# A change to a kernel

A Trainium2 kernel in Tile for eight cores. Each change is traced through the code before it is run; then its result is given, and at the end why.

## The inputs

From the reference program:

~~~python
kernel_name = 'mk_macaron_d1_jaxref_r4_376ae8'
~~~

The reference program's inputs, by name, type and shape, before any split over the cores:

~~~text
L0_attn_x: bfloat16 [4, 2048, 256]
L0_attn_Wk: bfloat16 [256, 256]
L0_attn_Wv: bfloat16 [256, 256]
L0_attn_Wr: bfloat16 [256, 256]
L0_attn_Wo: bfloat16 [256, 256]
L0_attn_time_decay: bfloat16 [256]
L0_attn_time_first: bfloat16 [256]
L0_attn_mixer_scale: bfloat16 [256]
L0_attn_Wfc: bfloat16 [1024, 256]
L0_attn_Wmlp: bfloat16 [256, 1024]
L0_attn_mlp_scale: bfloat16 [256]
L0_ffn_Wq: bfloat16 [256, 256]
L0_ffn_bq: bfloat16 [256]
L0_ffn_Wk: bfloat16 [256, 256]
L0_ffn_bk: bfloat16 [256]
L0_ffn_Wv: bfloat16 [256, 256]
L0_ffn_bv: bfloat16 [256]
L0_ffn_Wp: bfloat16 [256, 256]
L0_ffn_bp: bfloat16 [256]
L0_ffn_Wr: bfloat16 [15, 256]
L0_ffn_br: bfloat16 [15]
L0_ffn_Ws: bfloat16 [2, 256]
L0_ffn_bs: bfloat16 [2]
L0_ffn_temperature: bfloat16 [16, 1, 1]
L0_ffn_query_embedding: bfloat16 [16, 1, 16]
~~~

## The kernel

This version passes the check below. Parts that the changes do not touch are left out, as marked.

~~~python
import contextlib
import numpy as np
import concourse.bass as bass
from concourse import mybir
F32 = mybir.dt.float32
BF = mybir.dt.bfloat16
AF = mybir.ActivationFunctionType
OP = mybir.AluOpType
AX = mybir.AxisListType
ET = mybir.EngineType
GRP = [list(range(8))]
EPS = 1e-5
RMS_EPS = 1e-6
NB = 4
W = 256
LAT = 180.0
class Chain:
    def __init__(self, prio, gen=None):
        self.prio, self.gen, self.t, self.last, self.req = prio, gen, 0.0, "DVE", ("dve", 0)
class Sched:
    def __init__(self):
        self.clk = {"PE": 0.0, "ACT": 0.0, "DVE": 0.0}
        self.misc_q, self.lock, self.cur, self.gens = [0.0], None, Chain(0), []
        self.cols = 0.0
    def add(self, e, cost):
        c = self.cur
        start = max(self.clk[e], c.t + (LAT if c.last != e else (0.0 if e == "PE" else 50.0)))
        self.clk[e] = c.t = start + cost
        c.last = e
    def spawn(self, prio, gen, t=None):
        c = Chain(prio, gen)
        c.t = self.cur.t if t is None else t
        self.gens.append(c)
        self.gens.sort(key=lambda g: g.prio)
    def hold(self):
        self.lock = self.cur
    def free(self):
        self.misc_q, self.lock = [self.cur.t], None
# ... lines 39 to 52 left out
        old, self.cur = self.cur, c
# ... lines 54 to 63 left out
        self.cur = old
    def can(self, c, limit):
        t = self.start(c)
        if t is None:
            return False
        k = c.req[0]
        if k == "until":
            return True
        if k == "pe":
            return t + c.req[1] <= limit
        if k == "act":
            return t <= self.clk["ACT"] + 100
        return t <= max(self.clk["DVE"], self.clk["ACT"] - 700) + 100
    def fill(self, limit):
        go = True
        while go:
            go = False
            for c in list(self.gens):
                if self.can(c, limit):
                    self.step(c)
                    go = True
                    break
    def force(self):
        best = None
        for c in self.gens:
            t = self.start(c)
            if t is not None:
                t += 300.0 * min(c.prio, 10)
                if best is None or t < best[0]:
                    best = (t, c)
        assert best is not None, [(c.prio, c.req) for c in self.gens]
        self.step(best[1])
class Eng:
    def __init__(self, eng, name, st):
        self._e, self._n, self._st = eng, name, st
# ... lines 99 to 125 left out
def input_shard_spec():
    return {"L0_attn_x": (("core_a", "core_b"), None, None)}
def kernel(tc, ins, outs):
    nc = tc.nc
    out = outs[0]
    st = Sched()
    V, S, G, T = Eng(nc.vector, "DVE", st), Eng(nc.scalar, "ACT", st), nc.gpsimd, Eng(nc.tensor, "PE", st)
# ... lines 133 to 142 left out
    with es:
# ... lines 144 to 146 left out
        wk = es.enter_context(tc.sbuf_pool(name="wk", bufs=1))
        sm = es.enter_context(tc.sbuf_pool(name="sm", bufs=3))
        ptp = es.enter_context(tc.sbuf_pool(name="ptp", bufs=5))
        xch = es.enter_context(tc.sbuf_pool(name="xch", bufs=1))
        ps = es.enter_context(tc.psum_pool(name="ps", bufs=2))
        pacc = es.enter_context(tc.psum_pool(name="pacc", bufs=1))
        pm = es.enter_context(tc.psum_pool(name="pm", bufs=1))
        def misc(shape, dt=F32):
            return pm.tile(shape, dt, name="misc", tag="misc")
        identb = cst.tile([128, 128], BF, name="identb")
        nc.gpsimd.dma_start(out=identb[:], in_=ident_d[:, :])
        x_sb = [act.tile([128, 4, 256], BF, name=f"x_{b}") for b in range(NB)]
        def load_x(b, s):
            start = b * 512 + (par * 256 if s == 0 else (256 - par * 256))
            nc.sync.dma_start(
                out=x_sb[b][:, 2 * s:2 * s + 2, :],
                in_=x_in[0, bass.ds(start, 256), :].rearrange("(t p) d -> p t d", p=128),
            )
        def load_w(key, rows, cols, eng):
            p = min(128, rows)
            t = nat.tile([p, (rows + 127) // 128, cols], BF, name=f"n_{key}")
            eng.dma_start(out=t[:], in_=ins[key][:, :].rearrange("(c p) d -> p c d", p=p))
            return t
        def bcast(key, n, ap=None):
            t = cst.tile([128, n], BF, name=f"b_{key}")
            src = ap if ap is not None else ins[key][:]
            nc.gpsimd.dma_start(out=t[:], in_=src.partition_broadcast(128))
            return t
# ... lines 175 to 186 left out
        zT1 = [act.tile([128, 2, 512], BF, name=f"zT1_{b}") for b in range(NB)]
        qpad = act.tile([128, 2, 4, 4, 32], BF, name="qpad")
        V.memset(qpad[:], 0.0)
        wqT = cst.tile([128, 2, 256], BF, name="wqT")
        wvT = cst.tile([128, 2, 256], BF, name="wvT")
        wkT = cst.tile([128, 2, 256], BF, name="wkT")
        wp_n = load_w("L0_ffn_Wp", 256, 256, nc.sync)
        g_n = nat.tile([17, 1, 256], BF, name="g_n")
# ... lines 195 to 204 left out
        def new_kv(nm):
            o = KV()
            o.nm = nm
            o.kT = [[act.tile([128, 512], BF, name=f"kT{nm}_{g}_{b}") for b in range(NB)] for g in range(2)]
            o.v = [act.tile([128, 4, 16, 17], BF, name=f"v{nm}_{b}") for b in range(NB)]
            for b in range(NB):
                G.memset(o.v[b][:, :, :, 16:17], 1.0)
            o.qT = [None] * NB
            o.mT = [None] * NB
            return o
        kv1 = new_kv("a")
        kv2 = new_kv("b")
        bg_ = cst.tile([128, 17], BF, name="bg")
# ... lines 218 to 220 left out
        bph = cst.tile([128, 256], F32, name="bph")
        G.tensor_scalar(bph[:], bp_b[:], 0.5, 0.0, OP.mult, OP.add)
        def chan(key, nm):
            t = cst.tile([128, 2], BF, name=nm + "_h")
            nc.gpsimd.dma_start(out=t[:], in_=ins[key][:].rearrange("(c p) -> p c", p=128))
            return t
# ... lines 227 to 230 left out
        parf = cst.tile([128, 1], F32, name="parf")
        nc.sync.dma_start(out=parf[:], in_=par_d[bass.ds(pid, 1), :].rearrange("o p -> p o"))
        iot = cst.tile([128, W], F32, name="iot")
        iot_d = nc.inline_tensor(np.arange(W, dtype=np.float32)[None, :], name="iota_c")
        nc.gpsimd.dma_start(out=iot[:], in_=iot_d[0, :].partition_broadcast(128))
        part = [act.tile([128, 2, 2, 8, 17], F32, name=f"part{b}") for b in range(NB)]
        okt = cst.tile([128, 2, 8], F32, name="okt")
        G.memset(okt[:], 1.0)
        etd = cst.tile([128, 2], F32, name="etd")
        ew = cst.tile([128, 2], F32, name="ew")
        dec = cst.tile([128, 2], F32, name="dec")
        eu = cst.tile([128, 2], F32, name="eu")
        ewp = cst.tile([128, 2, W], F32, name="ewp")
        sp = cst.tile([128, 16], F32, name="sp")
        qesp = cst.tile([128, 2, 16, 16], F32, name="qesp")
        es.enter_context(tc.manual_schedule(engines={ET.PE, ET.Activation, ET.DVE}))
        done = set()
        A, D = ("act", 0), ("dve", 0)
        def P(c=430, dep=None):
            c = c * 0.62
            return ("pe", c) if dep is None else ("pe", c, dep)
        def now():
            return st.cur.t
        def until(*keys):
            return ("until", lambda: all(k in done for k in keys))
        def acquire(k):
            return ("until", lambda: k not in held)
        held = set()
        one1 = cst.tile([1, 128], BF, name="one1")
        V.memset(one1[:], 1.0)
        mhalf = cst.tile([128, 4], F32, name="mhalf")
        G.memset(mhalf[:], -0.5)
        ones = cst.tile([128, 128], BF, name="ones")
        G.memset(ones[:], 1.0)
        onec = cst.tile([128, 1], BF, name="onec")
        G.memset(onec[:], 1.0)
        def rsqrt_act(dst):
            S.activation(dst, dst, AF.Ln)
            S.activation(dst, dst, AF.Exp, scale=-0.5)
        def rsqrt_pool(dst, add):
            n = 1
            for d in dst.shape[1:]:
                n *= d
            if add:
                G.tensor_scalar(dst, dst, add, None, OP.add)
            nh = mhalf[:, 0:n] if len(dst.shape) == 2 else mhalf[:, 0:n].rearrange("p (a b) -> p a b", b=dst.shape[2])
            G.tensor_tensor(dst, dst, nh, OP.pow)
            st.cur.t, st.cur.last = st.cur.t + LAT + 165 * n + 100, "POOL"
        def stats(xt, ts, nm="b"):
            bs = sm.tile([128, 4, 6], F32, name="bst", tag="bst")
            mv = sm.tile([128, 4, 2], F32, name="bmv", tag="bmv" + nm)
            for t in ts:
                V.bn_stats(bs[:, t, :], xt[:, t, :])
            for t in ts:
                V.bn_aggr(mv[:, t, :], bs[:, t, :])
            return mv
        def apply_ln(xt, dst, mv, rs, ts):
            for t in ts:
                V.tensor_scalar(dst[:, t, :], xt[:, t, :], mv[:, t, 0:1], rs[:, t:t + 1], OP.subtract, OP.mult)
        def two(first, second, dep=None):
            yield P(430, dep)
            st.hold()
            first()
            yield P(430)
            second()
        def transp(src, dst, ts):
            n = len(ts)
            pt = misc([128, 2, n, 128], BF)
            for c in range(2):
                for i, t in enumerate(ts):
                    T.transpose(pt[:, c, i, :], src[:, t, c * 128:(c + 1) * 128], identb[:])
            V.tensor_copy(dst, pt[:].rearrange("p c t q -> p c (t q)"))
            st.free()
        def transp4(src, dst):
            pt = misc([128, 2, 4, 128], BF)
            for c in range(2):
                for t in range(4):
                    T.transpose(pt[:, c, t, :], src[:, t, c * 128:(c + 1) * 128], identb[:])
                if c == 0:
                    st.hold()
                    yield P()
            V.tensor_copy(dst, pt[:].rearrange("p c t q -> p c (t q)"))
            st.free()
        def k_mm(p, g, zT, c, lo, hi):
            T.matmul(p[:, lo:hi], lhsT=wkT[:, c, 128 * g:128 * g + 128], rhs=zT[:, c, lo:hi], start=(c == 0), stop=(c == 1))
        def k_proj(kv, b, g, zT, dep):
            yield P(430, dep)
            st.hold()
            p = misc([128, 512])
            k_mm(p, g, zT, 0, 0, 512)
            yield P()
            k_mm(p, g, zT, 1, 0, 512)
            V.tensor_copy(kv.kT[g][b][:], p[:])
            st.free()
            done.add((kv.nm, "k", b, g, 0))
            done.add((kv.nm, "k", b, g, 1))
        def v_proj(kv, b, t2, zT, dep=None):
# ... lines 328 to 344 left out
        def kv_steps(kv, b, zT, dep):
            yield from k_proj(kv, b, 0, zT, dep)
            yield from v_proj(kv, b, 0, zT, dep)
            yield from v_proj(kv, b, 1, zT, dep)
            yield from k_proj(kv, b, 1, zT, dep)
        def q_transp(dst, src):
            p = misc([128, 4, W], BF)
            for g in range(4):
                for t in range(2):
                    T.transpose(p[:, g, t * 128:(t + 1) * 128], src[:, t, g].rearrange("p j d -> p (j d)"), identb[:])
                if g == 1:
                    st.hold()
                    yield P()
            V.tensor_copy(dst, p[:])
            st.free()
        def put_q(qf):
            for e in range(2):
                V.tensor_tensor(
                    qpad[:].rearrange("p t (g e) j d -> p (t g) e j d", e=2)[:, :, e, :, 16 * e:16 * e + 16],
                    qf[:].rearrange("p t (g j e d) -> p (t g) j e d", j=4, e=2, d=16)[:, :, :, e, :],
                    qesp[:].rearrange("p t (g j e) d -> p (t g) j e d", j=4, e=2)[:, :, :, e, :], OP.add,
                )
        def q_steps(kv, b, zT, safe=False):
# ... lines 368 to 371 left out
            qf = wk.tile([128, 2, 256], F32, name="qf", tag="qf")
# ... lines 373 to 380 left out
            sq = wk.tile([128, 2, 256], F32, name="sq", tag="sq")
            V.tensor_tensor(sq[:], qf[:], qf[:], OP.mult)
            ss = sm.tile([128, 32], F32, name="ss", tag="ss")
# ... lines 384 to 397 left out
            kv.qT[b] = act.tile([128, 4, W], BF, name=f"qT{kv.nm}_{b}", tag=f"qT{b}")
            yield from q_transp(kv.qT[b][:], qpad)
            if safe:
                yield until(*[(kv.nm, "k", bb, g, s) for bb in range(NB) for g in range(2) for s in range(2)])
                mx = sm.tile([128, 2, 16, NB], F32, name="mx", tag="mx", bufs=1)
                for h in range(16):
                    g, j, e = h // 8, h % 8 // 2, h % 2
                    for t in range(2):
                        for bb in range(NB):
                            yield P()
                            p = misc([128, 512])
                            T.matmul(
                                p[:], lhsT=kv.qT[b][32 * j:32 * j + 32, 2 * g + e, t * 128:(t + 1) * 128],
                                rhs=kv.kT[g][bb][32 * j:32 * j + 32, :], start=True, stop=True,
                            )
                            V.tensor_reduce(mx[:, t, h, bb:bb + 1], p[:], axis=AX.X, op=OP.max)
                            st.free()
                yield D
                mr = sm.tile([128, 2, 16], F32, name="mr", tag="mr", bufs=1)
                V.tensor_reduce(mr[:], mx[:], axis=AX.X, op=OP.max)
                mpad = wk.tile([128, 2, 4, 4, 32], BF, name="mpad", tag="sq")
                V.memset(mpad[:], 0.0)
# ... lines 420 to 426 left out
                kv.mT[b] = wk.tile([128, 4, W], BF, name=f"mT{b}", tag=("x10", "x11", "y0", "y1")[b])
                yield from q_transp(kv.mT[b][:], mpad)
            held.discard("q")
            done.add((kv.nm, "q", b))
        def wtrans(nat_t, dst, o0, ic, n, p=128):
            pt = misc([128, n, p], BF)
            for o in range(n):
                T.transpose(pt[:, o, :], nat_t[:, o0 + o, ic * 128:(ic + 1) * 128], identb[0:p, 0:p])
            V.tensor_copy(dst, pt[:])
            st.free()
        def wtrans256(nat_t, dst4):
            pt = misc([128, 2, 2, 128], BF)
            for ic in range(2):
                for o in range(2):
                    T.transpose(pt[:, ic, o, :], nat_t[:, o, ic * 128:(ic + 1) * 128], identb[:])
            V.tensor_copy(dst4, pt[:])
            st.free()
        def o4(t):
            return t[:].rearrange("p c (o q) -> p c o q", o=2)
        part_used = {}
        def normalize(hdst, G2, src):
            rc = sm.tile([128, 2, 8], F32, name="rc", tag="rc")
            V.reciprocal(rc[:], src[:, :, :, 16])
            V.tensor_tensor(okt[:], okt[:], src[:, :, :, 16], OP.max)
            for q in range(2):
                V.tensor_tensor(
                    hdst[:, q, G2 * 128:(G2 + 1) * 128].rearrange("p (j d) -> p j d", d=16), src[:, q, :, 0:16],
                    rc[:, q, :].unsqueeze(2).to_broadcast([128, 8, 16]), OP.mult,
                )
            V.tensor_tensor(okt[:], okt[:], rc[:], OP.max)
        hts = {}
        def job(kv, qb, blocks):
            lastj = blocks[-1] == NB - 1
            def on_group(G2, acc):
                k = (kv.nm, qb, G2)
                pa = part[qb][:, G2]
                if k in part_used:
                    V.tensor_tensor(pa, acc, pa, OP.add)
                else:
                    V.tensor_copy(pa, acc)
                part_used[k] = 1
                acc_t[0] = st.cur.t
                if lastj:
                    st.spawn(-1, finish(G2))
            def finish(G2):
                yield D
                if (kv.nm, qb) not in hts:
                    hts[kv.nm, qb] = act.tile([128, 2, 256], BF, name=f"h{kv.nm}{qb}", tag=f"h{qb}")
                normalize(hts[kv.nm, qb], G2, part[qb][:, G2])
                done.add(("h" + kv.nm, qb, G2))
            keys = [(b, t) for b in blocks for t in range(4)]
            for G2 in range(2):
                for kt, (b, t) in enumerate(keys):
                    for j in range(4):
                        yield (kv, qb, G2, b, t, j, kt == 0 and j == 0, kt == len(keys) - 1 and j == 3, on_group)
        att = Chain(0)
        def ensure(keys):
            for r in keys:
                guard = 0
                while r not in done:
                    st.force()
                    guard += 1
                    assert guard < 20000, r
        def emit_qk(ch, shift):
            for (kv, qb, G2, b, t, j, first, last, fn) in ch:
                ensure([(kv.nm, "q", qb), (kv.nm, "k", b, G2, t // 2)])
            att.t, att.last = max(att.t, st.clk["PE"]), "PE"
            sc = ps.tile([128, 3, 512], F32, name="sc", tag="sc")
            for i, (kv, qb, G2, b, t, j, first, last, fn) in enumerate(ch):
                nc.tensor.matmul(
                    sc[:, i, :], lhsT=kv.kT[G2][b][32 * j:32 * j + 32, t * 128:(t + 1) * 128],
                    rhs=kv.qT[qb][32 * j:32 * j + 32, 2 * G2:2 * G2 + 2, :].rearrange("p e q -> p (e q)"),
                    start=True, stop=not shift,
                )
                if shift:
                    nc.tensor.matmul(
                        sc[:, i, :], lhsT=ones[32 * j:32 * j + 1, :],
                        rhs=kv.mT[qb][32 * j:32 * j + 1, 2 * G2:2 * G2 + 2, :].rearrange("p e q -> p (e q)"),
                        start=False, stop=True,
                    )
            st.clk["PE"] = max(st.clk["PE"], st.clk["ACT"] + LAT) + 390
            return sc, st.clk["PE"]
        cur = [None]
        acc_t = [0.0]
        live = [False]
        def new_acc():
            cur[0] = pacc.tile([128, 512], F32, name="acc", tag="acc")
        def keep_warm(n, start=False):
            for i in range(n):
                nc.tensor.matmul(cur[0][:, 272:512], lhsT=identb[:], rhs=wqT[:].rearrange("p c d -> p (c d)")[:, 0:240], start=start and i == 0, stop=False, skip_group_check=True)
                st.clk["PE"] += 126
                st.cols += 240
        def emit_av(items):
            for i, pt, (kv, qb, G2, b, t, j, first, last, fn) in items:
                ensure([(kv.nm, "v", b, t // 2)])
                if first:
                    st.clk["PE"] = max(st.clk["PE"], acc_t[0] + LAT)
                    new_acc()
                acc = cur[0][:, 0:272].rearrange("p (q h d) -> p q h d", q=2, h=8)
                live[0] = not last
                for gg in range(2):
                    h = 2 * j + gg
                    for q in range(2):
                        nc.tensor.matmul(
                            acc[:, q, h, :], lhsT=pt[:, i, gg * W + q * 128:gg * W + (q + 1) * 128],
                            rhs=kv.v[b][:, t, 8 * G2 + h, :],
                            start=(first and gg == 0 and q == 0), stop=(last and gg == 1 and q == 1),
                            skip_group_check=True,
                        )
                st.clk["PE"] += 120
                if last:
                    old, st.cur = st.cur, att
                    att.t, att.last = st.clk["PE"], "PE"
                    fn(G2, acc)
                    st.cur = old
        def run_stream(items, shift=False):
            chs = [items[i:i + 3] for i in range(0, len(items), 3)]
            scs = {0: emit_qk(chs[0], shift)}
            if len(chs) > 1:
                scs[1] = emit_qk(chs[1], shift)
            todo = []
            if not shift:
                new_acc()
                keep_warm(8, True)
                live[0] = True
            due = 0.0
            for c in range(len(chs)):
                n = len(chs[c])
                pt = ptp.tile([128, 3, 512], BF, name="pt", tag="pt")
                sc, ready = scs.pop(c)
                nc.scalar.activation(pt[:, 0:n, :], sc[:, 0:n, :], AF.Exp)
                st.clk["ACT"] = max(st.clk["ACT"], ready + LAT) + 51 + 427 * n
                if c + 2 < len(chs):
                    scs[c + 2] = emit_qk(chs[c + 2], shift)
                todo += [(i, pt, it) for i, it in enumerate(chs[c])]
                cut = len(todo)
                for k in range(1, len(todo)):
                    if todo[k][2][6] and c + 1 < len(chs):
                        cut = k
                        break
                if todo[0][2][6] and len(todo) <= 6 and c + 1 < len(chs) and acc_t[0] + LAT > st.clk["PE"] + 50:
                    cut = 0
                emit_av(todo[:cut])
                todo = todo[cut:]
                st.cols = 0.0
                limit = st.clk["ACT"] + 1331 + SLACK
                st.fill(limit)
                due = min(2400.0, due + WARM + (1200 if c % 6 == 5 else 0) - st.cols)
                if ("kv2", NB - 1) not in done and not shift and live[0] and due > 0:
                    n = min(int(due / 240 + 0.5), int((limit - st.clk["PE"]) / 126) + (2 if due > 1300 else 0))
                    keep_warm(max(0, n))
                    due -= 240 * max(0, n)
                due = max(due, 0.0)
        SLACK = 450
        WARM = 760
        sp_t = sm.tile([128, 16], F32, name="tabs", bufs=1)
        bst = sm.tile([128, 4, 6], F32, name="bst_r", bufs=1)
        mv0 = sm.tile([128, 4, 2], F32, name="bmv_r", bufs=1)
        rs0 = sm.tile([128, 4], F32, name="lrs_r", bufs=1)
        z0 = wk.tile([128, 4, 256], BF, name="z", tag="z")
        xa = x_sb[0]
        ra = ps.tile([128, 3, 1024], BF, name="sc", tag="sc")
        def wbank(k, nat_t):
            v = ra[:, k, 0:512].rearrange("p (c o q) -> p c o q", c=2, o=2)
            for ic in range(2):
                for o in range(2):
                    T.transpose(v[:, ic, o, :], nat_t[:, o, ic * 128:(ic + 1) * 128], identb[:])
            return v
        def bn(ts):
            for t in ts:
                V.bn_stats(bst[:, t, :], xa[:, t, :])
            for t in ts:
                V.bn_aggr(mv0[:, t, :], bst[:, t, :])
            V.tensor_scalar(rs0[:, ts[0]:ts[0] + 2], mv0[:, ts[0]:ts[0] + 2, 1], EPS, None, OP.add)
# ... lines 601 to 617 left out
        qb0 = pacc.tile([128, 2, 256], F32, name="acc", tag="acc")
# ... lines 619 to 622 left out
        sq = wk.tile([128, 2, 256], F32, name="sq", tag="sq")
# ... lines 624 to 632 left out
        ss = sm.tile([128, 32], F32, name="ss", tag="ss")
# ... lines 634 to 643 left out
        qf = wk.tile([128, 2, 256], F32, name="qf", tag="qf")
# ... lines 645 to 648 left out
        def kbank(g):
            p = ps.tile([128, 3, 512], F32, name="sc", tag="sc")[:, 0, :]
            for c in range(2):
                k_mm(p, g, zT1[0], c, 0, 512)
            S.activation(kv1.kT[g][0][:], p, AF.Copy)
            done.add(("a", "k", 0, g, 0))
            done.add(("a", "k", 0, g, 1))
# ... lines 656 to 659 left out
        kv1.qT[0] = act.tile([128, 4, W], BF, name="qTa_0", tag="qT0")
        def qt_half(hf, bank, evac):
            for i in range(2):
                for t in range(2):
                    T.transpose(bank[:, i, t * 128:(t + 1) * 128], qpad[:, t, 2 * hf + i].rearrange("p j d -> p (j d)"), identb[:])
            evac(kv1.qT[0][:, 2 * hf:2 * hf + 2, :], bank[:])
        qt_half(0, pacc.tile([128, 2, W], BF, name="acc", tag="acc"), V.tensor_copy)
# ... lines 667 to 673 left out
        def ln_all():
            for b in range(1, NB):
# ... lines 676 to 678 left out
                rs = sm.tile([128, 4], F32, name="lrs", tag="lrsk")
# ... lines 680 to 682 left out
                z = wk.tile([128, 4, 256], BF, name="z", tag="z")
# ... lines 684 to 688 left out
        def kv1_block(b):
            yield until(("zT1", b), "blk0")
            yield from kv_steps(kv1, b, zT1[b], zt1_t[b])
        wpT = cst.tile([128, 2, 256], BF, name="wpT")
        wgT = cst.tile([128, 2, 17], BF, name="wgT")
        w2k = cst.tile([128, 2, 256], BF, name="w2k")
        w2v = cst.tile([128, 2, 256], BF, name="w2v")
        w2r = cst.tile([128, 2, 256], BF, name="w2r")
        w2o = cst.tile([128, 2, 256], BF, name="w2o")
        wfc = cst.tile([128, 2, 1024], BF, name="wfc")
        wml = cst.tile([128, 8, 256], BF, name="wml")
        ms = cst.tile([128, 2], F32, name="ms")
        mls = cst.tile([128, 2], F32, name="mls")
        netd = cst.tile([128, 2], F32, name="netd")
        def q1_block(b):
            yield until(("zT1", b))
            st.cur.t = zt1_t[b]
            yield from q_steps(kv1, b, zT1[b])
        def weights():
            yield until(*[("a", "k", b, 1, 1) for b in range(NB)])
            yield P(430)
            wtrans256(wp_n, o4(wpT))
            for ic in range(2):
                yield P(100)
                wtrans(g_n, wgT[:, ic, :].unsqueeze(1), 0, ic, 1, 17)
            yield A
            S.activation(etd[:], td_h[:], AF.Exp)
            S.activation(eu[:], tf_h[:], AF.Exp)
            yield D
            V.tensor_scalar(netd[:], etd[:], -1.0, None, OP.mult)
            V.tensor_copy(ms[:], ms_h[:])
            V.tensor_copy(mls[:], mls_h[:])
            for o in range(2):
                V.tensor_scalar(w2o_n[:, o, :], w2o_n[:, o, :], ms[:, o:o + 1], None, OP.mult)
            yield A
            S.activation(ew[:], etd[:], AF.Exp, scale=-1.0)
            S.activation(dec[:], etd[:], AF.Exp, scale=-float(W))
            for c in range(2):
                S.activation(ewp[:, c, :], iot[:], AF.Exp, scale=netd[:, c:c + 1])
            w_t = now()
            for n_, d in ((w2k_n, w2k), (w2v_n, w2v), (w2r_n, w2r), (w2o_n, w2o)):
                yield P(430, w_t)
                wtrans256(n_, o4(d))
            for ic in range(2):
                for hf in range(2):
                    yield P(430, w_t)
                    wtrans(wfc_n, wfc[:, ic, 512 * hf:512 * hf + 512].rearrange("p (o q) -> p o q", o=4), 4 * hf, ic, 4)
            yield D
            for o in range(2):
                V.tensor_scalar(wml_n[:, o, :], wml_n[:, o, :], mls[:, o:o + 1], None, OP.mult)
            for o in range(2):
                for hf in range(2):
                    yield P()
                    pt = misc([128, 4, 128], BF)
                    for i in range(4):
                        ic = 4 * hf + i
                        T.transpose(pt[:, i, :], wml_n[:, o, ic * 128:(ic + 1) * 128], identb[:])
                    V.tensor_copy(wml[:, 4 * hf:4 * hf + 4, o * 128:(o + 1) * 128], pt[:])
                    st.free()
            done.add("w")
        def ffn_post(hb, res, dst, nm):
            yield P(430)
            hT = wk.tile([128, 2, W], BF, name="hT", tag="hT" + nm)
            transp(hb, hT[:], range(2))
            yield P(60)
            gp = misc([128, 2, 17])
            for q in range(2):
                for c in range(2):
                    T.matmul(gp[:, q, :], lhsT=hT[:, c, q * 128:(q + 1) * 128], rhs=wgT[:, c, :], start=(c == 0), stop=(c == 1))
            lg = sm.tile([128, 2, 20], F32, name="lg", tag="lg" + nm, bufs=1)
            V.tensor_tensor(lg[:, :, 0:17], gp[:], bg_[:].unsqueeze(1).to_broadcast([128, 2, 17]), OP.add)
            st.free()
            top = sm.tile([128, 2, 8], F32, name="top", tag="top")
            for q in range(2):
                V.max(top[:, q, :], lg[:, q, 0:15])
            smx = sm.tile([128, 2, 1], F32, name="smx", tag="smx")
            V.tensor_tensor(smx[:], lg[:, :, 15:16], lg[:, :, 16:17], OP.max)
            V.tensor_tensor(lg[:, :, 17:20], top[:, :, 0:3], top[:, :, 0:1].to_broadcast([128, 2, 3]), OP.subtract)
            V.tensor_tensor(lg[:, :, 15:17], lg[:, :, 15:17], smx[:].to_broadcast([128, 2, 2]), OP.subtract)
            V.tensor_tensor(lg[:, :, 0:15], lg[:, :, 0:15], top[:, :, 0:1].to_broadcast([128, 2, 15]), OP.subtract)
            yield A
            S.activation(lg[:], lg[:], AF.Exp)
            yield D
            sums = sm.tile([128, 3, 2], F32, name="sums", tag="sums")
            V.tensor_reduce(sums[:, 0, :], lg[:, :, 0:15], axis=AX.X, op=OP.add)
            V.tensor_reduce(sums[:, 1, :], lg[:, :, 15:17], axis=AX.X, op=OP.add)
            V.tensor_reduce(sums[:, 2, :], lg[:, :, 17:20], axis=AX.X, op=OP.add)
            rc = sm.tile([128, 2, 2], F32, name="grc", tag="grc")
            V.reciprocal(rc[:], sums[:, 0:2, :])
            gt = sm.tile([128, 2], F32, name="gt", tag="gt")
            V.tensor_tensor(gt[:], sums[:, 2, :], rc[:, 0, :], OP.mult)
            V.scalar_tensor_tensor(gt[:], gt[:], 3.0, lg[:, :, 16], OP.mult, OP.mult)
            V.tensor_tensor(gt[:], gt[:], lg[:, :, 15], OP.add)
            V.tensor_tensor(gt[:], gt[:], rc[:, 1, :], OP.mult)
            yield P()
            st.hold()
            p = misc([128, 2, 256])
            for q in range(2):
                if q:
                    yield P()
                for c in range(2):
                    T.matmul(p[:, q, :], lhsT=hT[:, c, q * 128:(q + 1) * 128], rhs=wpT[:, c, :], start=(c == 0), stop=(c == 1))
            for q in range(2):
                V.scalar_tensor_tensor(dst[:, q, :], p[:, q, :], gt[:, q:q + 1], res[:, q, :], OP.mult, OP.add)
            st.free()
        def allgather(mine, every, pat, stream):
            with tc.collective(replica_groups=GRP, shared_outs=[every[:]], sems=1, stream=stream) as cc:
                (recv,) = cc.sems
                cc.remote_dma_broadcast_einops(every[:], mine, remote_sem=recv, repeat=pat)
                cc.wait_inc(recv, 16, acquire=[every[:]])
        chain = {"C": None}
        x2rs = {}
        def mid(b, safe=False):
            nb = str(b % 2)
            yield until(("ha", b, 0), ("ha", b, 1), "w")
            yield until(*([("mid", b - 2)] if b >= 2 else []))
            xr = wk.tile([128, 2, 256], F32, name="xr", tag="y" + nb)
            G.tensor_tensor(xr[:], x_sb[b][:, 0:2, :], bph[:].unsqueeze(1).to_broadcast([128, 2, 256]), OP.add)
            x1 = wk.tile([128, 2, 256], F32, name="x1", tag="x1" + nb)
            yield from ffn_post(hts["a", b], xr, x1, nb)
            mv = stats(x1, range(2), nb)
            rr = sm.tile([128, 2, 2], F32, name="rr", tag="rr")
# ... lines 811 to 814 left out
            nrm = wk.tile([128, 2, 256], BF, name="nrm", tag="nrm" + nb)
            y = wk.tile([128, 2, 256], F32, name="y", tag="y" + nb)
            for t in range(2):
                V.tensor_scalar(nrm[:, t, :], x1[:, t, :], mv[:, t, 0:1], rr[:, 1, t:t + 1], OP.subtract, OP.mult)
            yield P(430)
            nT = wk.tile([128, 2, W], BF, name="nT", tag="nT" + nb)
            transp(nrm, nT[:], range(2))
            n_t = now()
            def proj(w, dep):
                yield P(430, dep)
                st.hold()
                p = misc([128, 2, W])
                for c in range(2):
                    if c:
                        yield P()
                    for ic in range(2):
                        T.matmul(p[:, c, :], lhsT=w[:, ic, c * 128:(c + 1) * 128], rhs=nT[:, ic, :], start=(ic == 0), stop=(ic == 1))
                return p
            kS = wk.tile([128, 2, W], F32, name="kS", tag="kS" + nb)
            p = yield from proj(w2k, n_t)
            V.tensor_copy(kS[:], p[:])
            st.free()
            kvv = wk.tile([128, 2, W], F32, name="kvv", tag="kvv" + nb)
# ... lines 838 to 840 left out
            stt = wk.tile([128, 2, W + 1], F32, name="stt", tag="stt" + nb)
            E = sm.tile([128, 2], F32, name="E", tag="E")
# ... lines 843 to 846 left out
            Eg = xch.tile([128, 8, 2], F32, name=f"Eg{b}", tag=f"Eg{b}")
# ... lines 848 to 853 left out
            sg = wk.tile([128, 2, W], F32, name="sg", tag="kS" + nb)
# ... lines 855 to 865 left out
            Ep = sm.tile([128, 2], F32, name="Ep", tag="Ep")
            V.tensor_copy(Ep[:], Eg[:, bass.ds(peer, 1), :].rearrange("p o f -> p (o f)"))
            df = sm.tile([128, 2], F32, name="df", tag="df")
            V.tensor_tensor(df[:], Ep[:], E[:], OP.subtract)
            Ee = sm.tile([128, 2], F32, name="Ee", tag="Ee")
            V.scalar_tensor_tensor(Ee[:], df[:], parf[:, 0:1], E[:], OP.mult, OP.add)
            mids = sm.tile([128, 2], F32, name="mids", tag="mids")
            init = sm.tile([128, 2], F32, name="init", tag="init")
            C = chain["C"]
# ... lines 875 to 882 left out
            rw = wk.tile([128, 2, W], BF, name="rw", tag="rw" + nb)
# ... lines 884 to 886 left out
            nC = cst.tile([128, 2], F32, name=f"C{b}", tag=f"C{b}")
            Eo = sm.tile([128, 2], F32, name="Eo", tag="Eo")
# ... lines 889 to 904 left out
            r2 = sm.tile([128, 2], F32, name="r2", tag="r2")
# ... lines 906 to 909 left out
            n2 = wk.tile([128, 2, 256], BF, name="n2", tag="nrm" + nb)
# ... lines 911 to 913 left out
            n2T = wk.tile([128, 2, W], BF, name="n2T", tag="nT" + nb)
# ... lines 915 to 919 left out
            h2 = wk.tile([128, 8, W], BF, name="h2", tag="h2")
            for m2 in range(4):
# ... lines 922 to 930 left out
                hu = wk.tile([128, 2, W], BF, name="hu", tag="hu", bufs=2)
                V.tensor_copy(hu[:], p[:])
                st.free()
                hl = wk.tile([128, 2, W], BF, name="hl", tag="hl")
                V.scalar_tensor_tensor(hl[:], hu[:], 0.5, hu[:], OP.mult, OP.max)
                V.tensor_tensor(h2[:, 2 * m2:2 * m2 + 2, :], hl[:], hl[:], OP.mult)
            x2 = wk.tile([128, 2, 256], F32, name="x2", tag="kvv" + nb)
            h_t = now()
            for q in range(2):
                for hh in range(4):
                    yield P()
                    if q == 0 and hh == 0:
                        st.hold()
                        p = misc([128, 2, 256])
                    for m in range(2 * hh, 2 * hh + 2):
                        T.matmul(p[:, q, :], lhsT=h2[:, m, q * 128:(q + 1) * 128], rhs=wml[:, m, :], start=(m == 0), stop=(m == 7))
# ... lines 947 to 950 left out
            rs = sm.tile([128, 4], F32, name="lrs", tag="lrs")
            V.tensor_scalar(rs[:, 0:2], mv[:, 0:2, 1], EPS, None, OP.add)
            if b % 2 == 0:
                x2rs[b // 2] = nat.tile([128, 4, 256], F32, name=f"x2r{b}", tag=("n_L0_attn_Wfc", "n_L0_attn_Wmlp")[b // 2])
            x2r = x2rs[b // 2][:, 2 * (b % 2):2 * (b % 2) + 2, :]
            G.tensor_tensor(x2r, x2[:], bph[:].unsqueeze(1).to_broadcast([128, 2, 256]), OP.add)
            rsqrt_pool(rs[:, 0:2], 0.0)
            yield D
            z2 = wk.tile([128, 2, 256], BF, name="z2", tag="nrm" + nb)
            apply_ln(x2, z2, mv, rs, (0, 1))
            yield until(*([("kv2", b - 2)] if b >= 2 else []))
            yield P(430)
            zT = act.tile([128, 2, 512], BF, name=f"zT2_{b}", tag="zT2", bufs=2)
            transp(z2, zT[:, :, 0:W], range(2))
            zm = wk.tile([128, 2 * W], BF, name="zm", tag="zm" + nb)
            V.tensor_copy(zm[:].rearrange("p (c n) -> p c n", c=2), zT[:, :, 0:W])
            zg = xch.tile([128, 8, 2 * W], BF, name=f"zg{b}", tag="g", bufs=2)
            allgather(zm[:], zg, "R p f -> S p R f", "z")
            done.add(("mid", b))
            st.spawn((25, 35, 39, 49)[b], kv2_block(b, zT, zg, st.cur.t + 7000, safe))
        def kv2_block(b, zT, zg, tz, safe):
            if not safe:
                yield from q_steps(kv2, b, zT)
            st.cur.t = max(st.cur.t, tz)
            yield D
            V.tensor_copy(zT[:, :, W:2 * W], zg[:, bass.ds(peer, 1), :].rearrange("p o (c n) -> p (o c) n", c=2))
            yield from kv_steps(kv2, b, zT, now())
            done.add(("kv2", b))
            if safe:
                V.tensor_copy(zT1[b][:, :, 0:W], zT[:, :, 0:W])
        def post(b, final=False):
            yield until(("hb", b, 0), ("hb", b, 1))
            o = wk.tile([128, 514], BF, name="o", tag="o")
            x2r = x2rs[b // 2][:, 2 * (b % 2):2 * (b % 2) + 2, :]
            yield from ffn_post(hts["b", b], x2r, o[:, 0:512].rearrange("p (t d) -> p t d", t=2), "0")
            if final:
                okm = sm.tile([128, 1], F32, name="okm", bufs=1)
                V.tensor_reduce(okm[:], okt[:].rearrange("p a b -> p (a b)"), axis=AX.X, op=OP.max)
                V.tensor_scalar(o[:, 512:513], okm[:], 1e30, None, OP.is_le)
                V.memset(o[:, 513:514], 0.0)
            n = 514 if final else 512
            og = xch.tile([128, 8, n], BF, name=f"og{b}", tag="g", bufs=2)
            allgather(o[:, 0:n], og, "R p f -> S p R f", "o")
            for r in range(8):
                row = b * 512 + (r % 2) * 256
                nc.sync.dma_start(
                    out=out[r // 2, row:row + 256, :].rearrange("(t p) d -> p t d", p=128),
                    in_=og[:, r, 0:512].rearrange("p (t d) -> p t d", t=2),
                )
            if final:
                fin["og"] = og
        fin = {}
        def drain():
            while st.gens:
                st.force()
        st.spawn(1, ln_all())
        for b in range(1, NB):
            st.spawn(1 + b, kv1_block(b))
            st.spawn((0, 6, 15, 18)[b], q1_block(b))
        st.spawn(7, weights())
        for b in range(NB):
            st.spawn(10 + 10 * b, mid(b))
            st.spawn(60, post(b, b == NB - 1))
        items = []
        for bl in ([0], [1], [2], [3]):
            items += job(kv1, 0, bl)
        for qb in range(1, NB):
            items += job(kv1, qb, range(NB))
        for qb, bl in ((0, [0]), (1, [0]), (0, [1]), (1, [1]), (2, [0, 1]), (0, [2]), (1, [2]), (2, [2]), (3, [0, 1, 2]), (0, [3]), (1, [3]), (2, [3]), (3, [3])):
            items += job(kv2, qb, bl)
        run_stream(items)
        drain()
        og = fin["og"]
        okr = sm.tile([128, 1], F32, name="okr", bufs=1)
        V.tensor_reduce(okr[:], og[:, :, 512], axis=AX.X, op=OP.min)
        okb = sm.tile([128, 1], BF, name="okb", bufs=1)
        V.tensor_copy(okb[:], okr[:])
        pk = misc([1, 1])
        T.matmul(pk[:], lhsT=okb[:], rhs=onec[:], start=True, stop=True)
        bad = sm.tile([1, 1], mybir.dt.int32, name="bad", bufs=1)
        V.tensor_scalar(bad[:], pk[:], 127.5, None, OP.is_lt)
        st.free()
        rv = nc.values_load(bad[0:1, 0:1], min_val=0, max_val=1)
        with tc.If(rv != 0, preferred_fallthrough_block=False):
            keep = {k for k in done if k in ("w",) or k[0] in ("a", "zT1") and k[1] != "q"}
            done.clear()
            done.update(keep)
            part_used.clear()
            hts.clear()
            x2rs.clear()
            for b in range(NB):
                st.spawn(0, q_steps(kv1, b, zT1[b], True))
                drain()
            items = []
            for b in range(NB):
                items += job(kv1, b, range(NB))
            run_stream(items, True)
            for b in range(NB):
                st.spawn(0, mid(b, True))
                drain()
            for b in range(NB):
                st.spawn(0, q_steps(kv2, b, zT1[b], True))
                drain()
            items = []
            for b in range(NB):
                items += job(kv2, b, range(NB))
            run_stream(items, True)
            for b in range(NB):
                st.spawn(0, post(b))
                drain()
~~~

## The check

Each version is built for the chip and then run in the instruction-level simulator with its race detector on. The run must end, and the outputs must be finite and agree with the reference within bounds. A version can fail by a data race, a semaphore race, a deadlock, NaN or inf, wrong values, a read of memory that it has not written, or a refusal by the build. The simulator fills memory that was never written with NaN and refuses most reads of bytes that still belong to an earlier tile. Tile gives a tile its slot at its first write; tiles of one tag take their slots in the order in which the code first writes them, while other ready work may be reordered; a deadlock over slots is found when the kernel is built.

## Change 1, to the kernel above

~~~diff
--- before.py
+++ after.py
@@ -444,17 +444,34 @@
         def o4(t):
             return t[:].rearrange("p c (o q) -> p c o q", o=2)
         part_used = {}
-        def normalize(hdst, G2, src):
+        def normalize(hdst, G2, src, qs=(0, 1)):
+            a, z = qs[0], qs[-1] + 1
             rc = sm.tile([128, 2, 8], F32, name="rc", tag="rc")
-            V.reciprocal(rc[:], src[:, :, :, 16])
-            V.tensor_tensor(okt[:], okt[:], src[:, :, :, 16], OP.max)
-            for q in range(2):
+            V.reciprocal(rc[:, a:z], src[:, a:z, :, 16])
+            V.tensor_tensor(okt[:, a:z], okt[:, a:z], src[:, a:z, :, 16], OP.max)
+            for q in qs:
                 V.tensor_tensor(
                     hdst[:, q, G2 * 128:(G2 + 1) * 128].rearrange("p (j d) -> p j d", d=16), src[:, q, :, 0:16],
                     rc[:, q, :].unsqueeze(2).to_broadcast([128, 8, 16]), OP.mult,
                 )
-            V.tensor_tensor(okt[:], okt[:], rc[:], OP.max)
+            V.tensor_tensor(okt[:, a:z], okt[:, a:z], rc[:, a:z], OP.max)
         hts = {}
+        def half_job(kv, qb, b, hf):
+            def on_group(G2, acc):
+                pa = part[qb][:, G2, hf]
+                V.tensor_tensor(pa, acc[:, hf], pa, OP.add)
+                acc_t[0] = st.cur.t
+                st.spawn(-1, fin_half(G2))
+            def fin_half(G2):
+                yield D
+                if (kv.nm, qb) not in hts:
+                    hts[kv.nm, qb] = act.tile([128, 2, 256], BF, name=f"h{kv.nm}{qb}", tag=f"h{qb}")
+                normalize(hts[kv.nm, qb], G2, part[qb][:, G2], (hf,))
+                done.add(("h" + kv.nm, qb, G2, hf))
+            for G2 in range(2):
+                for t in (0, 2):
+                    for j in range(4):
+                        yield (kv, qb, G2, b, t, (j, hf), t == 0 and j == 0, t == 2 and j == 3, on_group)
         def job(kv, qb, blocks):
             lastj = blocks[-1] == NB - 1
             def on_group(G2, acc):
@@ -493,6 +510,15 @@
             att.t, att.last = max(att.t, st.clk["PE"]), "PE"
             sc = ps.tile([128, 3, 512], F32, name="sc", tag="sc")
             for i, (kv, qb, G2, b, t, j, first, last, fn) in enumerate(ch):
+                if isinstance(j, tuple):
+                    for s in range(2):
+                        o = 32 * j[0]
+                        nc.tensor.matmul(
+                            sc[:, i, 256 * s:256 * s + 256], lhsT=kv.kT[G2][b][o:o + 32, (t + s) * 128:(t + s + 1) * 128],
+                            rhs=kv.qT[qb][o:o + 32, 2 * G2:2 * G2 + 2, 128 * j[1]:128 * j[1] + 128],
+                            start=True, stop=True,
+                        )
+                    continue
                 nc.tensor.matmul(
                     sc[:, i, :], lhsT=kv.kT[G2][b][32 * j:32 * j + 32, t * 128:(t + 1) * 128],
                     rhs=kv.qT[qb][32 * j:32 * j + 32, 2 * G2:2 * G2 + 2, :].rearrange("p e q -> p (e q)"),
@@ -524,15 +550,15 @@
                     new_acc()
                 acc = cur[0][:, 0:272].rearrange("p (q h d) -> p q h d", q=2, h=8)
                 live[0] = not last
-                for gg in range(2):
-                    h = 2 * j + gg
-                    for q in range(2):
-                        nc.tensor.matmul(
-                            acc[:, q, h, :], lhsT=pt[:, i, gg * W + q * 128:gg * W + (q + 1) * 128],
-                            rhs=kv.v[b][:, t, 8 * G2 + h, :],
-                            start=(first and gg == 0 and q == 0), stop=(last and gg == 1 and q == 1),
-                            skip_group_check=True,
-                        )
+                if isinstance(j, tuple):
+                    dst = [(j[1], 2 * j[0] + u % 2, t + u // 2) for u in range(4)]
+                else:
+                    dst = [(u % 2, 2 * j + u // 2, t) for u in range(4)]
+                for u, (q, h, tk) in enumerate(dst):
+                    nc.tensor.matmul(
+                        acc[:, q, h, :], lhsT=pt[:, i, 128 * u:128 * u + 128], rhs=kv.v[b][:, tk, 8 * G2 + h, :],
+                        start=(first and u == 0), stop=(last and u == 3), skip_group_check=True,
+                    )
                 st.clk["PE"] += 120
                 if last:
                     old, st.cur = st.cur, att
@@ -746,49 +772,52 @@
                     V.tensor_copy(wml[:, 4 * hf:4 * hf + 4, o * 128:(o + 1) * 128], pt[:])
                     st.free()
             done.add("w")
-        def ffn_post(hb, res, dst, nm):
+        def ffn_post(hb, res, dst, nm, ts=(0, 1)):
+            n = len(ts)
             yield P(430)
             hT = wk.tile([128, 2, W], BF, name="hT", tag="hT" + nm)
-            transp(hb, hT[:], range(2))
+            transp(hb, hT[:, :, 0:128 * n], ts)
             yield P(60)
-            gp = misc([128, 2, 17])
-            for q in range(2):
+            gp = misc([128, n, 17])
+            for q in range(n):
                 for c in range(2):
                     T.matmul(gp[:, q, :], lhsT=hT[:, c, q * 128:(q + 1) * 128], rhs=wgT[:, c, :], start=(c == 0), stop=(c == 1))
-            lg = sm.tile([128, 2, 20], F32, name="lg", tag="lg" + nm, bufs=1)
-            V.tensor_tensor(lg[:, :, 0:17], gp[:], bg_[:].unsqueeze(1).to_broadcast([128, 2, 17]), OP.add)
+            lgt = sm.tile([128, 2, 20], F32, name="lg", tag="lg" + nm, bufs=1)
+            lg = lgt[:, 0:n, :]
+            V.tensor_tensor(lg[:, :, 0:17], gp[:], bg_[:].unsqueeze(1).to_broadcast([128, n, 17]), OP.add)
             st.free()
             top = sm.tile([128, 2, 8], F32, name="top", tag="top")
-            for q in range(2):
+            for q in range(n):
                 V.max(top[:, q, :], lg[:, q, 0:15])
             smx = sm.tile([128, 2, 1], F32, name="smx", tag="smx")
-            V.tensor_tensor(smx[:], lg[:, :, 15:16], lg[:, :, 16:17], OP.max)
-            V.tensor_tensor(lg[:, :, 17:20], top[:, :, 0:3], top[:, :, 0:1].to_broadcast([128, 2, 3]), OP.subtract)
-            V.tensor_tensor(lg[:, :, 15:17], lg[:, :, 15:17], smx[:].to_broadcast([128, 2, 2]), OP.subtract)
-            V.tensor_tensor(lg[:, :, 0:15], lg[:, :, 0:15], top[:, :, 0:1].to_broadcast([128, 2, 15]), OP.subtract)
+            V.tensor_tensor(smx[:, 0:n], lg[:, :, 15:16], lg[:, :, 16:17], OP.max)
+            V.tensor_tensor(lg[:, :, 17:20], top[:, 0:n, 0:3], top[:, 0:n, 0:1].to_broadcast([128, n, 3]), OP.subtract)
+            V.tensor_tensor(lg[:, :, 15:17], lg[:, :, 15:17], smx[:, 0:n].to_broadcast([128, n, 2]), OP.subtract)
+            V.tensor_tensor(lg[:, :, 0:15], lg[:, :, 0:15], top[:, 0:n, 0:1].to_broadcast([128, n, 15]), OP.subtract)
             yield A
-            S.activation(lg[:], lg[:], AF.Exp)
+            S.activation(lg, lg, AF.Exp)
             yield D
             sums = sm.tile([128, 3, 2], F32, name="sums", tag="sums")
-            V.tensor_reduce(sums[:, 0, :], lg[:, :, 0:15], axis=AX.X, op=OP.add)
-            V.tensor_reduce(sums[:, 1, :], lg[:, :, 15:17], axis=AX.X, op=OP.add)
-            V.tensor_reduce(sums[:, 2, :], lg[:, :, 17:20], axis=AX.X, op=OP.add)
+            V.tensor_reduce(sums[:, 0, 0:n], lg[:, :, 0:15], axis=AX.X, op=OP.add)
+            V.tensor_reduce(sums[:, 1, 0:n], lg[:, :, 15:17], axis=AX.X, op=OP.add)
+            V.tensor_reduce(sums[:, 2, 0:n], lg[:, :, 17:20], axis=AX.X, op=OP.add)
             rc = sm.tile([128, 2, 2], F32, name="grc", tag="grc")
-            V.reciprocal(rc[:], sums[:, 0:2, :])
-            gt = sm.tile([128, 2], F32, name="gt", tag="gt")
-            V.tensor_tensor(gt[:], sums[:, 2, :], rc[:, 0, :], OP.mult)
-            V.scalar_tensor_tensor(gt[:], gt[:], 3.0, lg[:, :, 16], OP.mult, OP.mult)
-            V.tensor_tensor(gt[:], gt[:], lg[:, :, 15], OP.add)
-            V.tensor_tensor(gt[:], gt[:], rc[:, 1, :], OP.mult)
+            V.reciprocal(rc[:, :, 0:n], sums[:, 0:2, 0:n])
+            gtt = sm.tile([128, 2], F32, name="gt", tag="gt")
+            gt = gtt[:, 0:n]
+            V.tensor_tensor(gt, sums[:, 2, 0:n], rc[:, 0, 0:n], OP.mult)
+            V.scalar_tensor_tensor(gt, gt, 3.0, lg[:, :, 16], OP.mult, OP.mult)
+            V.tensor_tensor(gt, gt, lg[:, :, 15], OP.add)
+            V.tensor_tensor(gt, gt, rc[:, 1, 0:n], OP.mult)
             yield P()
             st.hold()
-            p = misc([128, 2, 256])
-            for q in range(2):
+            p = misc([128, n, 256])
+            for q in range(n):
                 if q:
                     yield P()
                 for c in range(2):
                     T.matmul(p[:, q, :], lhsT=hT[:, c, q * 128:(q + 1) * 128], rhs=wpT[:, c, :], start=(c == 0), stop=(c == 1))
-            for q in range(2):
+            for q in range(n):
                 V.scalar_tensor_tensor(dst[:, q, :], p[:, q, :], gt[:, q:q + 1], res[:, q, :], OP.mult, OP.add)
             st.free()
         def allgather(mine, every, pat, stream):
@@ -978,26 +1007,36 @@
             done.add(("kv2", b))
             if safe:
                 V.tensor_copy(zT1[b][:, :, 0:W], zT[:, :, 0:W])
-        def post(b, final=False):
+        def post(b):
             yield until(("hb", b, 0), ("hb", b, 1))
-            o = wk.tile([128, 514], BF, name="o", tag="o")
+            o = wk.tile([128, 512], BF, name="o", tag="o")
             x2r = x2rs[b // 2][:, 2 * (b % 2):2 * (b % 2) + 2, :]
-            yield from ffn_post(hts["b", b], x2r, o[:, 0:512].rearrange("p (t d) -> p t d", t=2), "0")
-            if final:
-                okm = sm.tile([128, 1], F32, name="okm", bufs=1)
-                V.tensor_reduce(okm[:], okt[:].rearrange("p a b -> p (a b)"), axis=AX.X, op=OP.max)
-                V.tensor_scalar(o[:, 512:513], okm[:], 1e30, None, OP.is_le)
-                V.memset(o[:, 513:514], 0.0)
-            n = 514 if final else 512
-            og = xch.tile([128, 8, n], BF, name=f"og{b}", tag="g", bufs=2)
-            allgather(o[:, 0:n], og, "R p f -> S p R f", "o")
+            yield from ffn_post(hts["b", b], x2r, o[:].rearrange("p (t d) -> p t d", t=2), "0")
+            og = xch.tile([128, 8, 512], BF, name=f"og{b}", tag="g", bufs=2)
+            allgather(o[:], og, "R p f -> S p R f", "o")
             for r in range(8):
                 row = b * 512 + (r % 2) * 256
                 nc.sync.dma_start(
                     out=out[r // 2, row:row + 256, :].rearrange("(t p) d -> p t d", p=128),
-                    in_=og[:, r, 0:512].rearrange("p (t d) -> p t d", t=2),
+                    in_=og[:, r, :].rearrange("p (t d) -> p t d", t=2),
                 )
-            if final:
+        def post_half(b, hf):
+            yield until(("hb", b, 0, hf), ("hb", b, 1, hf))
+            n = 258 if hf else 256
+            o = wk.tile([128, n], BF, name="o", tag="o" if hf else "oh")
+            x2r = x2rs[b // 2][:, 2 * (b % 2) + hf:2 * (b % 2) + hf + 1, :]
+            yield from ffn_post(hts["b", b], x2r, o[:, 0:256].unsqueeze(1), "12"[hf], (hf,))
+            if hf:
+                okm = sm.tile([128, 1], F32, name="okm", bufs=1)
+                V.tensor_reduce(okm[:], okt[:].rearrange("p a b -> p (a b)"), axis=AX.X, op=OP.max)
+                V.tensor_scalar(o[:, 256:257], okm[:], 1e30, None, OP.is_le)
+                V.memset(o[:, 257:258], 0.0)
+            og = xch.tile([128, 8, n], BF, name=f"og{b}{hf}", tag="g", bufs=2)
+            allgather(o[:], og, "R p f -> S p R f", "o")
+            for r in range(8):
+                row = b * 512 + (r % 2) * 256 + hf * 128
+                nc.sync.dma_start(out=out[r // 2, row:row + 128, :], in_=og[:, r, 0:256])
+            if hf:
                 fin["og"] = og
         fin = {}
         def drain():
@@ -1010,19 +1049,24 @@
         st.spawn(7, weights())
         for b in range(NB):
             st.spawn(10 + 10 * b, mid(b))
-            st.spawn(60, post(b, b == NB - 1))
+            if b < NB - 1:
+                st.spawn(60, post(b))
+        for hf in range(2):
+            st.spawn(61, post_half(NB - 1, hf))
         items = []
         for bl in ([0], [1], [2], [3]):
             items += job(kv1, 0, bl)
         for qb in range(1, NB):
             items += job(kv1, qb, range(NB))
-        for qb, bl in ((0, [0]), (1, [0]), (0, [1]), (1, [1]), (2, [0, 1]), (0, [2]), (1, [2]), (2, [2]), (3, [0, 1, 2]), (0, [3]), (1, [3]), (2, [3]), (3, [3])):
+        for qb, bl in ((0, [0]), (1, [0]), (0, [1]), (1, [1]), (2, [0, 1]), (0, [2]), (1, [2]), (2, [2]), (3, [0, 1, 2]), (0, [3]), (1, [3]), (2, [3])):
             items += job(kv2, qb, bl)
+        for hf in range(2):
+            items += half_job(kv2, NB - 1, NB - 1, hf)
         run_stream(items)
         drain()
         og = fin["og"]
         okr = sm.tile([128, 1], F32, name="okr", bufs=1)
-        V.tensor_reduce(okr[:], og[:, :, 512], axis=AX.X, op=OP.min)
+        V.tensor_reduce(okr[:], og[:, :, 256], axis=AX.X, op=OP.min)
         okb = sm.tile([128, 1], BF, name="okb", bufs=1)
         V.tensor_copy(okb[:], okr[:])
         pk = misc([1, 1])
~~~

### Trace

1. The diff, hunk by hunk.
   - `normalize` takes `qs` and slices `rc`, `okt`, `src` by `a:z`.
   - `half_job` is new: it updates `part[qb][:, G2, hf]`, spawns `fin_half`, and yields items whose `j` is a tuple.
   - `emit_qk` gains a branch of two 256-column matmuls into one `sc` bank.
   - `emit_av` builds a `dst` list.
   - `ffn_post` takes `ts`, with `n` columns throughout.
   - `post` loses `final`. `post_half` is new, with tags "oh", "o", "g", "hT1"/"hT2", "lg1"/"lg2".
   - Spawning, job list and the `okr` column (512 to 256) change.

2. Score layout. For a tuple item, s=0 writes `sc[:, i, 0:256]` and s=1 writes columns 256 to 511. The moving operand is `kv.qT[qb][o:o + 32, 2 * G2:2 * G2 + 2, 128 * j[1]:128 * j[1] + 128]`, that is [32, 2, 128]. Column 256s + 128e + x therefore holds key tile t+s, head parity e, query x of half `hf`. Block u = 2s+e.

3. `emit_av` reads block u into `(j[1], 2 * j[0] + u % 2, t + u // 2)`. Block u=0 gives head 2j with tile t; u=1 gives head 2j+1 with tile t; u=2 gives head 2j with t+1; u=3 gives head 2j+1 with t+1. This agrees with step 2. For plain items, u = 2·gg + q gives (q, 2j+gg, t), the old order. Start falls at u=0 of the first item and stop at u=3 of the last, as before.

4. Does the second `start=True` in the same `sc` bank spoil the first half? It clears written-bits for the 2 KiB bank. The Trainium skill's PSUM page says only bits are cleared and bytes not written keep their data. Neither matmul accumulates, so all 512 columns are valid for the Exp. Both use row group 32·j[0], and the other items of a chunk have their own bank, so within a chunk two row tiles never share a bank.

5. Is the moving operand legal? It is three-dimensional with strides of 256 and 1, because e and x cannot be merged; the output is a flat 256. Both have 256 elements per partition and contraction over 32 partitions at the same start `o` as `lhsT`. Partition comes from dim 0 alone. The printed code has no other matmul with unequal ranks, so a rank check in the builder would be the one place for a refusal; the printed lines neither show nor suggest one.

6. Loop trips of `half_job`. For each G2, t=0 gives j=0..3 and t=2 gives j=0..3: 8 items, each covering two key tiles. Tiles 0 to 3 are all covered. First is (t=0, j=0), last is (t=2, j=3). Two halves of 16 items make 32, the count of the removed `job(kv2, 3, [3])`. The `ensure` keys `t // 2` are 0 and 1, and tile t+1 lies in the same pair.

7. Accumulator. Each group calls `new_acc()`, and its first matmul clears the bank. Only `acc[:, hf]` is written and only `acc[:, hf]` is read, [128, 8, 17] against `pa` of the same shape. The unwritten half is never read. One operand of the add is PSUM, the other SBUF, which the Vector engine accepts.

8. Was `part[3]` written before the add? `half_job` has no copy branch. The preceding entry `(3, [0, 1, 2])` goes through `job`, whose key ("b", 3, G2) is new, so it runs `V.tensor_copy(pa, acc)` over both halves. That closes it.

9. `normalize` with qs=(1,): a=1, z=2. `rc[:, 1:2]` is written and `rc[:, 1, :]` read; `rc[:, 0]` is untouched and unread. Default qs gives 0:2, the old action. `okt` was set to 1.0 over both halves at the start.

10. Keys. `fin_half` adds `("hb", 3, G2, hf)`; `post_half` waits for exactly these. Ordinary `post` and `mid` still use three-element keys from `job`. In the `tc.If` path `job` runs for all b and `post(b)` is spawned without the removed argument, so names agree. The `hts` tile is created by the first `fin_half`, before any `done` key of it.

11. `ffn_post` with ts=(1,), n=1. `transp` makes `pt` [128, 2, 1, 128], and the destination `hT[:, :, 0:128]` is [128, 2, 128]. Later reads use q=0 only, columns 0:128, all written. `gp` is [128, 1, 17]; `lg` columns 0:17 and 17:20 are written before Exp covers all 20. `sums[:, 0:2, 0:1]` and `rc[:, :, 0:1]` are [128, 2, 1]. `gt` is [128, 1]. `dst` and `res` are [128, 1, 256]. No read reaches column 1 of `smx`, `top` or `sums`.

12. Can the two halves block each other over slots? "hT" and "lg" carry "1" and "2" while `post(2)` carries "0", so these three chains have separate single slots. "hT1" was last used by `mid(3)`, ended before its `kv2_block` spawned. "top", "smx", "sums", "grc", "gt" have three slots for three chains. `start` and `step`, which fix the interleaving, are partly left out; but post(1) precedes post(2) by a job of 32 items, so a fourth live chain is not indicated. "o" is shared by `post(2)` and half 1, half a stream apart, and its reader is the exchange, which needs nothing from half 1.

13. Exchange. "g" has two slots; `zg` is 8·512·2 = 8192 bytes, `og` for half 1 is 8·258·2 = 4128, below the former 8224. `og31` may reuse the slot of `og2`; `shared_outs=[every[:]]` keeps the collective's handshake for the peers, and one order of code holds on all cores. Both go on stream "o" in turn.

14. Output rows. The old pattern `(t p)` put t at row + 128t; the new row adds `hf * 128` and writes 128 rows. All 256 rows per r are covered by the two halves. The flag is in column 256, written by `is_le`, and column 257 is zeroed; `okr` reads 256 of `fin["og"]`, which half 1 sets.

15. Does the flag cover half 0? `post_half(3, 1)` waits only for half-1 keys. `fin_half` of half 0 was spawned a full half earlier with priority -1, so `okt` holds it by then. A late one could affect only the overflow guard, not the values in range.

16. Space. "hT2" adds 1024 bytes, "oh" 512 and "lg2" 160, less small savings on "o" and "g"; the total cannot be formed.

17. Weighing. No certain fault was found. The riskiest new access is the split score bank with a strided moving operand; `dst = [(j[1], 2 * j[0] + u % 2, t + u // 2) for u in range(4)]` closes its values. What remains is a builder rank check or an interleaving over slots. The forecast is a pass.

Verdict before the run: it passes the check (chance of passing: 84 in 100).

### Result

The version passed the check.

## Why change 1 passed

A near version deadlocked:

~~~text
concourse.bass_interp.DeadlockException: Deadlock detected!
Tile misc_9029 (needed by I-9030, InstMatmult from kernel.py::124) is waiting for a slot of tag 'misc' (without tag= or offset=, a tile's tag is its name) of pool 'pm' (bufs=1); all of that tag's slots are held by misc_9025.
Tile hT_9024 (needed by I-9028, InstTensorCopy from kernel.py::124) is waiting for a slot of tag 'hT0' of pool 'wk' (bufs=1); all of that tag's slots are held by hT_8923.
If the tiles on a line above must be live at the same time, raise bufs= for their tag or give some of them another tag.
[cut]
~~~

From that version to this one (the hunks that bear on the fault; 3 others are left out):

~~~diff
--- before.py
+++ after.py
@@ -1026,5 +1026,5 @@
             o = wk.tile([128, n], BF, name="o", tag="o" if hf else "oh")
             x2r = x2rs[b // 2][:, 2 * (b % 2) + hf:2 * (b % 2) + hf + 1, :]
-            yield from ffn_post(hts["b", b], x2r, o[:, 0:256].unsqueeze(1), "0", (hf,))
+            yield from ffn_post(hts["b", b], x2r, o[:, 0:256].unsqueeze(1), "12"[hf], (hf,))
             if hf:
                 okm = sm.tile([128, 1], F32, name="okm", bufs=1)
~~~

The change is most fragile where several output chains run at once. `transp` takes the only 'misc' slot, transposes into it, then copies into `hT`. The chain yields, and its later `gp` and `p` matmuls read that `hT` and each need 'misc' again. Two chains that share an `hT` tag with one slot can therefore block each other.

The line that keeps them apart is `"12"[hf]`: the halves get 'hT1' and 'hT2', while `post(2)` keeps 'hT0'.

In the near version both halves passed `"0"`. The message shows the cycle. `hT_9024`, the target of the copy I-9028, waits for 'hT0', held by `hT_8923`. `misc_9029`, wanted by the matmul I-9030, waits for 'misc', held by `misc_9025`. Likely `misc_9025` is the later chain's transpose buffer, freed only by I-9028, and I-9030 is a `gp` or `p` matmul of the chain owning `hT_8923`. The message does not name the chains: they may be the two halves, or `post(2)` and a half.

The rule comes from the message: a tile waits for a slot of its tag, and both tags here have `bufs=1`. In the starting kernel all posts used `"0"`, but at the tail consecutive `kv2` jobs ended 32 items apart. The halves end 16 apart. That spacing is only a likely protection, since the deciding `start` and `step` are partly left out.

On a chip. No chip run of this version is shown, and a pass in the simulator leaves that open.

The trace in hindsight. Step 12 decided it: it asked whether the halves block each other over slots and closed that with the separate "1" and "2" suffixes.

One phrase there is false: "half a stream apart". The last items of `(2, [3])` and of half 1 are 16 + 16 = 32 items apart, in a stream of 1024 (512 for `kv1`, 512 for `kv2`). The sharing of "o" is thus closer than claimed, yet it held.

The byte counts recompute: 8·512·2 = 8192, 8·258·2 = 4128, 8·514·2 = 8224, and 1024, 512 and 160 for the added tags.

The pass settles the open doubts of step 5 (unequal operand ranks) and step 16 (space). Step 12's interleaving rested on partly left-out `start` and `step`.

To carry over. When one output chain is split into halves that can be live together, check each single-slot tag that a half holds across a yield while it again needs a shared single-slot PSUM tag. Give the concurrent chains separate tags there.
